# A change to a kernel

A Trainium2 kernel in raw Bass. Each change is traced through the code before it is run; then its result is given, and at the end why.

## The inputs

From the reference program:

~~~python
kernel_name = 'mk_rec_standalone_d1_rec_r8_a6b401'
~~~

The reference program's inputs, by name, type and shape:

~~~text
r_input_ids: int32 [512, 64]
L0_rec_item_emb: float32 [25001, 64]
L0_rec_pos_emb: float32 [64, 64]
L0_rec_ln1_g: float32 [2, 64]
L0_rec_ln1_b: float32 [2, 64]
L0_rec_Wq: float32 [2, 64, 64]
L0_rec_bq: float32 [2, 64]
L0_rec_Wk: float32 [2, 64, 64]
L0_rec_bk: float32 [2, 64]
L0_rec_Wv: float32 [2, 64, 64]
L0_rec_bv: float32 [2, 64]
L0_rec_ln2_g: float32 [2, 64]
L0_rec_ln2_b: float32 [2, 64]
L0_rec_W1: float32 [2, 64, 64]
L0_rec_b1: float32 [2, 64]
L0_rec_W2: float32 [2, 64, 64]
L0_rec_b2: float32 [2, 64]
L0_rec_lnf_g: float32 [64]
L0_rec_lnf_b: float32 [64]
L0_rec_out_item_emb: float32 [25000, 64]
~~~

## The kernel

This version passes the check below. Parts that the changes do not touch are left out, as marked.

~~~python
from contextlib import ExitStack
import concourse.bass as bass
from concourse import mybir
F32 = mybir.dt.float32
BF16 = mybir.dt.bfloat16
I32 = mybir.dt.int32
ALU = mybir.AluOpType
ACT = mybir.ActivationFunctionType
AX = mybir.AxisListType
P = 128
D = 64
EPS = 0.001
NEG = -2.0 ** 32
KEY_OFF = -2.0 ** 100
U = 4
J = 4
# ... lines 17 to 28 stand in the diff
    NITEMS = items_t.shape[1]
    B = out.shape[0]
    NROW = item_emb.shape[0]
    QL = B // 2
    LC = U * J * 2
    with ExitStack() as ctx:
        def sb(name, shape, dt=F32):
            return ctx.enter_context(nc.sbuf_tensor(name, shape, dt))
        def sem(name):
            return ctx.enter_context(nc.semaphore(name))
        banks = [ctx.enter_context(nc.psum_tensor(f"bank{i}", [P, 512], F32)) for i in range(8)]
        lo, hi = banks[:4], banks[4:]
        front = banks[:4]
        spare = banks[7]
        def back(stage, u):
            if stage == 0:
                return banks[4 + u]
            return banks[4 + ((stage - 1) * U + u) % 3]
        ident = sb("ident", [P, P])
        center = sb("center", [P, P])
# ... lines 49 to 64 stand in the diff
        bkrep = sb("bkrep", [P, W])
        ids_i = sb("ids_i", [P, n_tiles], I32)
        ids_f = sb("ids_f", [P, n_tiles])
        ids_n = sb("ids_n", [P, n_tiles])
        idx = sb("idx", [P, n_tiles], I32)
        idx_now = sb("idx_now", [P, U * T], I32)
        mask = sb("mask", [P, n_tiles])
        idl_i = sb("idl_i", [P, QL], I32)
        mlast = sb("mlast", [P, QL])
        emb = sb("emb", [P, U, W])
        seq = sb("seq", [P, U, W])
        seqT = sb("seqT", [P, U, W])
        KT = sb("KT", [P, U, W])
        V = sb("V", [P, U, W])
        xn = sb("xn", [P, U, W])
        xT = sb("xT", [P, U, W])
        QT = sb("QT", [P, U, W])
        att = sb("att", [P, U, W])
# ... lines 83 to 88 stand in the diff
        seq2 = sb("seq2", [P, U, W])
        stat = sb("stat", [P, U, T, 6])
# ... lines 91 to 97 stand in the diff
        QB = sb("QB", [P, U, ROWS])
        AB = sb("AB", [P, U, ROWS])
        s2 = sb("s2", [P, W])
        s2v = sb("s2v", [P, 4])
        PT2 = sb("PT2", [P, W])
        o2 = sb("o2", [P, P])
# ... lines 104 to 109 stand in the diff
        s_now = sem("s_now")
        s_gath = [sem(f"s_gath{u}") for u in range(U)]
        s_room = sem("s_room")
# ... lines 113 to 115 left out
        s_pre = sem("s_pre")
        s_m2 = sem("s_m2")
        s_mean = sem("s_mean")
# ... lines 119 to 125 stand in the diff
        p_K = sem("p_K")
        s_K = sem("s_K")
        p_V = sem("p_V")
# ... lines 129 to 131 left out
        p_xT = sem("p_xT")
# ... lines 133 to 138 left out
        s_exp = sem("s_exp")
        s_rec = sem("s_rec")
        s_inv = sem("s_inv")
        s_P = sem("s_P")
        p_PT = sem("p_PT")
        s_PT = sem("s_PT")
        p_z = sem("p_z")
        s_sq = sem("s_sq")
# ... lines 147 to 151 left out
        p_H = sem("p_H")
        s_H = sem("s_H")
        p_Y = sem("p_Y")
# ... lines 155 to 161 stand in the diff
        c_pc = sem("c_pc")
        c_cen = sem("c_cen")
        c_sq = sem("c_sq")
# ... lines 165 to 191 left out
        zr = xn[:, 0, 0:QL]
        zn = xn[:, 1, 0:QL]
        zx = xn[:, 2, 0:QL]
        zh = xn[:, 3, 0:QL]
        zy = att[:, 0, 0:QL]
        zt = x2T[:, 0, 0:QL]
        qml = att[:, 1, 0:QL]
        FT = att[:, 2, :]
# ... lines 200 to 204 left out
        NB = 500
        NC = 1000
        CH = NITEMS // NC
# ... lines 208 to 210 left out
        irem = [seqT[:, 0:2, :].rearrange("p a b -> p (a b)")[:, 0:NC],
                seqT[:, 2:4, :].rearrange("p a b -> p (a b)")[:, 0:NC]]
# ... lines 213 to 237 left out
        def tiles(buf, u):
            return buf[:, u, :].rearrange("p (t f) -> p t f", f=D)
        def spread(small):
            return small.unsqueeze(2).broadcast_to([P, T, D])
        n_const = [0]
        n_prep = [0]
        @block.sync
        def _(sp):
# ... lines 246 to 252 stand in the diff
            load(center[:, :], center_c)
# ... lines 254 to 265 stand in the diff
            sp.wait_ge(e_go, 1)
            for c in range(2):
                for h in range(2):
                    sp.dma_start(it32[c][D * h:D * h + D, :],
                                 items_t[:, c * NC:c * NC + NC]).then_inc(i_load[c], 16)
            def step(c2, k, more):
                c = c2 * 2 + k
                if more:
                    sp.wait_ge(i_rem, c + 1)
                    sp.wait_ge(i_hi, c + 1)
                    for h in range(2):
                        sp.dma_start(it32[k][D * h:D * h + D, :],
                                     items_t[:, bass.ds((c + 2) * NC, NC)]).then_inc(i_load[k], 16)
                for t in range(NT):
                    sp.wait_ge(o_even, (c * NT + t) + 1)
                    sp.wait_ge(o_odd, (c * NT + t) + 1)
                    sp.dma_start(out[P * t:P * t + P, bass.ds(c * NC, NC)],
                                 ost[k * NT + t]).then_inc(o_st[k], 16)
            with sp.Fori(0, (CH - 3) // 2) as c2:
                step(c2, 0, True)
                step(c2, 1, True)
            last = (CH - 3) // 2
            step(last, 0, True)
            step(last, 1, False)
            step(last + 1, 0, False)
            for k in range(2):
                sp.wait_ge(o_st[k], 16 * NT * ((CH + 1 - k) // 2))
        @block.gpsimd
        def _(pool):
            pool.memset(wbd[:, :, :], 0.0).then_inc(s_zero, 1)
            pool.memset(QB[:, :, :], 0.0).then_inc(s_zero, 1)
            def gather(i, u):
                if u == 0:
                    if not isinstance(i, int) or i > 0:
                        for v in range(U):
                            pool.wait_ge(s_gath[v], i * (16 * T))
                    pool.tensor_copy(idx_now[:, :], idx[:, bass.ds(i * (U * T), U * T)]).then_inc(s_now, 1)
                    pool.wait_ge(s_now, i + 1)
                if not isinstance(i, int) or i > 0:
                    pool.wait_ge(s_raw, (i - 1) * U + u + 1)
                pool.sem_inc(s_room, 1)
                for t in range(T):
                    pool.indirect_dma_start(
                        out=emb[:, u, D * t:D * t + D], out_offset=None, in_=item_emb,
                        in_offset=bass.IndirectOffsetOnAxis(ap=idx_now[:, u * T + t:u * T + t + 1], axis=0),
# ... lines 311 to 321 stand in the diff
            def prep(ins):
# ... lines 323 to 338 stand in the diff
                a, b = D * h, D * h + D
                blk = wbd[a:b, WV0, a:b]
# ... lines 341 to 346 stand in the diff
            prep(dve.tensor_copy(bv3[:, 0, :], bvr[:, :]))
            prep(dve.tensor_tensor(bvr[:, :], bvr[:, :], bv3[:, 0, :], ALU.subtract))
            prep(dve.tensor_copy(bv3[:, 1, :], bvr[:, :]))
            prep(dve.tensor_tensor(bvr[:, :], bvr[:, :], bv3[:, 1, :], ALU.subtract))
            prep(dve.tensor_copy(bv3[:, 2, :], bvr[:, :]))
            rows = bv_rows[:, :].rearrange("p (t f) -> p t f", f=D)
            part = [bv3[:, k, :].unsqueeze(1).broadcast_to([P, T, D]) for k in range(3)]
            prep(dve.tensor_scalar(rows, part[0], ident[:, 0:1], None, ALU.mult))
            for k in (1, 2):
                prep(dve.scalar_tensor_tensor(out=rows, in0=part[k], scalar=ident[:, k:k + 1], in1=rows,
                                              op0=ALU.mult, op1=ALU.add))
            prep(dve.memset(ones3[:, :], 1.0))
            prep(dve.memset(bkrep[:, :], 0.0))
            prep(dve.tensor_scalar(bkrep[:, :], bkrep[:, :], v1(BK1), None, ALU.add))
            causal_b = causal[:, :].unsqueeze(1).broadcast_to([P, T, D])
            pos_b = pos2[:, :].unsqueeze(1).broadcast_to([P, T, D])
            RSQRT = 11
            PRE_CHAIN = 5 + RSQRT
            def rsqrt_chain(step, v, y, t):
                step(dve.tensor_scalar(y.bitcast(I32), v.bitcast(I32), 1, None, ALU.logical_shift_right))
                step(dve.tensor_scalar(y.bitcast(I32), y.bitcast(I32), -1.0, RSQRT_MAGIC, ALU.mult, ALU.add))
                for _ in range(3):
                    step(dve.tensor_tensor(t, v, y, ALU.mult))
                    step(dve.scalar_tensor_tensor(out=t, in0=t, scalar=-0.5, in1=y, op0=ALU.mult, op1=ALU.mult))
                    step(dve.scalar_tensor_tensor(out=y, in0=t, scalar=1.5, in1=y, op0=ALU.add, op1=ALU.mult))
            def flat(k):
                return st[:, k, :, :].rearrange("p u t -> p (u t)")
            def pre_seq(i):
                for u in range(U):
                    n = i * U + u
                    m = mask[:, bass.ds(n * T, T)]
                    if not isinstance(i, int) or i > 0:
                        dve.wait_ge(p_seqT, (i - 1) * U + u + 1)
                    dve.wait_ge(s_gath[u], (i + 1) * (16 * T))
                    dve.tensor_tensor(tiles(seq, u), tiles(emb, u), pos_b, ALU.add).then_inc(s_raw, 1)
                    dve.wait_ge(s_raw, n + 1)
                    dve.tensor_tensor(tiles(seq, u), tiles(seq, u), spread(m), ALU.mult).then_inc(s_seq, 1)
            def pre_bn(i, u):
                dve.wait_ge(s_seq, i * U + u + 1)
                for t in range(T):
                    last = dve.bn_stats(stat[:, u, t, :], seq[:, u, D * t:D * t + D])
                last.then_inc(s_stat, 1)
            def pre_rstd(i):
# ... lines 390 to 397 left out
                step(dve.tensor_tensor(st[:, SUM, :, :], me, mo, ALU.add))
                step(dve.tensor_tensor(st[:, DIF, :, :], me, mo, ALU.subtract))
                step(dve.tensor_tensor(flat(DIF), flat(DIF), flat(DIF), ALU.mult))
                dve.tensor_tensor(st[:, TMP, :, :], Me, Mo, ALU.add).then_inc(s_m2, 1)
                dve.tensor_scalar(flat(MEAN), flat(SUM), 0.5, None, ALU.mult).then_inc(s_mean, 1)
                dve.wait_ge(s_m2, i + 1)
                step(dve.scalar_tensor_tensor(out=flat(TMP), in0=flat(DIF), scalar=D / 4.0, in1=flat(TMP),
                                              op0=ALU.mult, op1=ALU.add))
                step(dve.tensor_scalar(flat(VAR), flat(TMP), 1.0 / D, EPS, ALU.mult, ALU.add))
                rsqrt_chain(step, flat(VAR), flat(RSTD), flat(TMP))
            def pre_norm(i):
                dve.wait_ge(s_mean, i + 1)
                for u in range(U):
# ... lines 411 to 416 stand in the diff
                    dve.tensor_tensor(tiles(xn, u), tiles(xn, u), spread(st[:, RSTD, u, :]),
                                      ALU.mult).then_inc(s_xn, 1)
# ... lines 419 to 432 stand in the diff
                    dve.wait_ge(p_S, n + 1)
                    if not isinstance(i, int) or i > 0:
                        dve.wait_ge(p_PT, (i - 1) * U + u + 1)
                    sc = front[u][:, :].rearrange("p (t k) -> p t k", k=D)
                    dve.scalar_tensor_tensor(out=tiles(att, u), in0=sc, scalar=NEG, in1=causal_b,
                                             op0=ALU.max, op1=ALU.min).then_inc(s_S, 1)
# ... lines 439 to 455 stand in the diff
            def back_norm(i):
                k = [0]
                def step(ins):
# ... lines 459 to 462 left out
                step(dve.tensor_scalar(flat(VAR2), flat(SQ), 1.0 / D, EPS, ALU.mult, ALU.add))
                rsqrt_chain(step, flat(VAR2), flat(RSTD2), flat(TMP2))
                for u in range(U):
                    z = back(0, u)[:, :].rearrange("p (t f) -> p t f", f=D)
                    dve.tensor_tensor(tiles(zn_, u), z, spread(st[:, RSTD2, u, :]), ALU.mult).then_inc(s_zn, 1)
            def back_out(i):
                for u in range(U):
                    n = i * U + u
                    if not isinstance(i, int) or i > 0:
                        dve.wait_ge(c_pS, i)
                    dve.wait_ge(p_Y, n + 1)
                    dve.scalar_tensor_tensor(out=seq2T[:, u, :], in0=back(3, u)[:, :], scalar=v1(B20),
                                             in1=x2T[:, u, :], op0=ALU.add, op1=ALU.add).then_inc(s_seq2T, 1)
                dve.wait_ge(s_seq2T, i * U + U)
                cols = seq2T[:, :, :].rearrange("p u (c q) -> p u c q", q=D)[:, :, :, D - 1]
                dve.tensor_tensor(xl[:, 0, :].rearrange("p (u c) -> p u c", u=U), cols,
                                  mlast[:, bass.ds(i * LC, LC)].rearrange("p (u c) -> p u c", u=U),
                                  ALU.mult).then_inc(c_last, 1)
            def back_tokens(i):
                for u in range(U):
                    n = i * U + u
                    if not isinstance(i, int) or i > 0:
                        dve.wait_ge(c_pO, i)
                    dve.wait_ge(p_seq2, n + 1)
                    m = mask[:, bass.ds(n * T, T)]
# ... lines 488 to 498 stand in the diff
                dve.tensor_copy(xl[:, 1, :], spare[:, 0:LC]).then_inc(c_cen, 1)
                dve.wait_ge(c_cen, i + 1)
                dve.tensor_tensor(xl[:, 2, :], xl[:, 1, :], xl[:, 1, :], ALU.mult).then_inc(c_sq, 1)
            def last_norm(i):
# ... lines 503 to 508 left out
                step(dve.tensor_scalar(xl[:, 3, :], spare[:, 0:LC], EPS, None, ALU.add))
                rsqrt_chain(step, xl[:, 3, :], xl[:, 4, :], xl[:, 6, :])
                dve.tensor_tensor(xl[:, 5, :], xl[:, 1, :], xl[:, 4, :], ALU.mult).then_inc(c_xn, 1)
            def last_scores(i):
# ... lines 513 to 516 left out
                dve.tensor_reduce(s2v[:, 0:1], s2[:, :], AX.X, ALU.max, negate=True).then_inc(c_max, 1)
            def last_probs(i):
                dve.wait_ge(c_exp, i + 1)
                dve.reciprocal(s2v[:, 2:3], s2v[:, 1:2]).then_inc(c_inv, 1)
                dve.wait_ge(c_inv, i + 1)
                dve.tensor_scalar(s2[:, :], s2[:, :], s2v[:, 2:3], None, ALU.mult).then_inc(c_P, 1)
# ... lines 523 to 525 left out
            def last_store(i):
                dve.wait_ge(c_pOT, i + 1)
                src = spare[:, 0:P].rearrange("p (u m) -> p u m", u=U)
                for h in range(2):
                    a, b = D * h, D * h + D
                    last = dve.tensor_copy(OT[a:b, bass.ds(i * LC, LC)].rearrange("p (u c) -> p u c", u=U),
                                           src[a:b, :, 2 * J * h:2 * J * h + 2 * J])
                last.then_inc(c_OT, 1)
            def body(i, p, a, b, c):
# ... lines 535 to 553 left out
                if a:
                    front_qmask(i)
                    front_scores(i)
                if c:
                    last_attended(i - 2)
                if b:
# ... lines 560 to 572 stand in the diff
            pre_rstd(0)
            pre_norm(0)
            body(0, True, True, False, False)
            body(1, True, True, True, False)
            with dve.Fori(2, STEPS - 1) as i:
                body(i, True, True, True, True)
            body(STEPS - 1, False, True, True, True)
            body(STEPS, False, False, True, True)
            body(STEPS + 1, False, False, False, True)
# ... lines 582 to 585 left out
            def rsqrt():
                own(dve.reciprocal(zr, zr))
                own(dve.tensor_tensor(zt, zv, zr, ALU.mult))
                own(dve.tensor_tensor(zt, zt, zr, ALU.mult))
                own(dve.tensor_scalar(zt, zt, -0.5, 1.5, ALU.mult, ALU.add))
                own(dve.tensor_tensor(zr, zr, zt, ALU.mult))
            dve.wait_ge(c_OT, STEPS)
            dve.drain().then_inc(e_go, 1)
            dve.wait_ge(e_pe, 2)
            own(dve.tensor_scalar(qml, hi[1][:, 0:QL], 0.0, None, ALU.not_equal))
            own(dve.scalar_tensor_tensor(out=za, in0=hi[0][:, 0:QL], scalar=v1(BV1), in1=qml,
                                         op0=ALU.add, op1=ALU.mult))
            own(dve.tensor_tensor(za, za, XL[:, :], ALU.add))
# ... lines 599 to 601 left out
            dve.tensor_scalar(zv, lo[1][:, 0:QL], EPS, None, ALU.add).then_inc(e_var, 1)
            dve.wait_ge(e_act, 2)
            rsqrt()
            own(dve.tensor_tensor(zn, zc, zr, ALU.mult))
            dve.wait_ge(e_act, 3)
            dve.wait_ge(e_pe, 6)
            own(dve.scalar_tensor_tensor(out=zy, in0=lo[3][:, 0:QL], scalar=v1(B21), in1=zx,
                                         op0=ALU.add, op1=ALU.add))
            own(dve.tensor_tensor(zy, zy, mlast[:, :], ALU.mult))
# ... lines 611 to 613 left out
            dve.tensor_scalar(zv, hi[3][:, 0:QL], EPS, None, ALU.add).then_inc(e_var, 1)
# ... lines 615 to 659 left out
        def _(act):
            def front_copy(i, out, p_sem, s_sem, func=ACT.Copy, **kw):
                for u in range(U):
                    act.wait_ge(p_sem, i * U + u + 1)
                    act.activation(out[:, u, :], front[u][:, :], func, **kw).then_inc(s_sem, 1)
            def front_values(i):
                for u in range(U):
                    if not isinstance(i, int) or i > 0:
                        act.wait_ge(p_z, (i - 1) * U + u + 1)
                    act.wait_ge(p_V, i * U + u + 1)
                    act.activation(V[:, u, :], front[u][:, :], ACT.Copy).then_inc(s_V, 1)
            def front_koffT(i):
                act.wait_ge(p_koff, i + 1)
                act.activation(koffT[:, :], front[0][0:U * T, 0:P], ACT.Copy).then_inc(s_koffT, 1)
            def front_exp(i):
                for u in range(U):
                    act.wait_ge(s_max, i * U + u + 1)
                    for t in range(T):
                        blk = att[:, u, D * t:D * t + D]
                        last = act.activation(blk, blk, ACT.Exp, bias=st[:, NMAX, u, t:t + 1],
                                              accum_out=st[:, ESUM, u, t:t + 1])
                    last.then_inc(s_exp, 1)
            def back_copy(i, k, out, p_sem, s_sem, func, groups=range(U), **kw):
                for u in groups:
                    act.wait_ge(p_sem, i * U + u + 1)
                    act.activation(out[:, u, :], back(k, u)[:, :], func, **kw).then_inc(s_sem, 1)
# ... lines 686 to 688 left out
            def last_affine(i):
# ... lines 690 to 692 left out
                act.activation(XL[:, bass.ds(i * LC, LC)], xl[:, 5, :], ACT.Identity, bias=v1(LN1B1),
                               scale=v1(LN1G1)).then_inc(c_XL, 1)
            def last_query(i):
                act.wait_ge(c_pq, i + 1)
                for h in range(2):
                    a, b = D * h, D * h + D
                    last = act.activation(QB[a:b, :, 2 * J * h:2 * J * h + 2 * J],
                                          spare[a:b, 0:LC].rearrange("p (u c) -> p u c", u=U), ACT.Identity,
                                          bias=vec8[a:b, 1:2], scale=0.125)
                last.then_inc(c_QB, 1)
# ... lines 703 to 708 left out
                act.activation(s2[:, :], s2[:, :], ACT.Exp, bias=s2v[:, 0:1],
                               accum_out=s2v[:, 1:2]).then_inc(c_exp, 1)
            def last_turned(i):
# ... lines 712 to 729 stand in the diff
                if c:
                    last_keys(i - 2)
                if a:
                    front_koffT(i)
                if b:
                    back_copy(i - 1, 1, x2T, p_x2T, s_x2T, ACT.Identity, bias=v1(LN2B0), scale=v1(LN2G0))
                if a:
                    front_copy(i, xT, p_xT, s_xT, ACT.Identity, bias=v1(LN1B0), scale=v1(LN1G0))
                if c:
                    last_exp(i - 2)
                if b:
                    back_copy(i - 1, 2, HT, p_H, s_H, ACT.Relu, bias=v1(B10))
                if a:
                    front_copy(i, QT, p_Q, s_Q, ACT.Identity, bias=vec8[:, 0:1], scale=0.125)
                if c:
                    last_turned(i - 2)
                if a:
                    front_exp(i)
                    front_copy(i, PT, p_PT, s_PT)
            body(0, True, False, False)
            body(1, True, True, False)
            with act.Fori(2, STEPS) as i:
                body(i, True, True, True)
            body(STEPS, False, True, True)
            body(STEPS + 1, False, False, True)
            act.wait_ge(e_dve, 4)
            act.activation(zs, lo[0][:, 0:QL], ACT.Square).then_inc(e_act, 1)
# ... lines 757 to 763 left out
            act.activation(zs, hi[2][:, 0:QL], ACT.Square).then_inc(e_act, 1)
# ... lines 765 to 796 left out
        def _(pe):
            def mm(o, l, r, start=True):
                return pe.matmul(o, l, r, start=start, stop=True, skip_group_check=True)
            def turn(bank, src):
                for j in range(J):
                    last = pe.transpose(bank[:, P * j:P * j + P], src[:, P * j:P * j + P], ident[:, :])
                return last
            pe.wait_ge(s_prep, n_prep[0])
            pe.wait_ge(s_const, n_const[0])
            def front_seqT(i):
                for u in range(U):
                    n = i * U + u
                    if not isinstance(i, int) or i > 0:
                        pe.wait_ge(s_PT, (i - 1) * U + u + 1)
                    pe.wait_ge(s_seq, n + 1)
                    turn(front[u], seq[:, u, :]).then_inc(p_seqT, 1)
            def front_keys(i):
                for u in range(U):
                    pe.wait_ge(s_seqT, i * U + u + 1)
                    mm(front[u][:, :], wbd[:, WK0, :], seqT[:, u, :]).then_inc(p_K, 1)
            def front_values(i):
                for u in range(U):
                    pe.wait_ge(s_K, i * U + u + 1)
                    mm(front[u][:, :], ones3[:, :], bv_rows[0:3, :])
                    for j in range(J):
                        last = mm(front[u][:, P * j:P * j + P], seqT[:, u, P * j:P * j + P], wbd[:, WV0, :], False)
                    last.then_inc(p_V, 1)
            def front_koffT(i):
                pe.wait_ge(s_V, i * U + 1)
                pe.wait_ge(s_koff, i + 1)
                pe.transpose(front[0][0:U * T, 0:P], koff[:, :], ident[:, :]).then_inc(p_koff, 1)
            def front_xT(i):
                pe.wait_ge(s_koffT, i + 1)
                for u in range(U):
                    n = i * U + u
                    pe.wait_ge(s_V, n + 1)
                    pe.wait_ge(s_xn, n + 1)
                    turn(front[u], xn[:, u, :]).then_inc(p_xT, 1)
            def front_query(i):
# ... lines 836 to 850 stand in the diff
                    for h in range(2):
                        a, b = D * h, D * h + D
                        for c in range(T):
# ... lines 854 to 861 stand in the diff
                if u < U - 1:
                    pe.wait_ge(before, i * U + u + 2)
                else:
                    pe.wait_ge(same, i * U + 1)
            def back_hidden(i):
                for u in range(U):
                    back_room(i, u, s_x2T, s_H)
                    pe.wait_ge(s_x2T, i * U + u + 1)
                    mm(back(2, u)[:, :], wbd[:, W10, :], x2T[:, u, :]).then_inc(p_H, 1)
            def back_out(i):
                for u in range(U):
                    back_room(i, u, s_H, s_seq2T)
                    pe.wait_ge(s_H, i * U + u + 1)
                    mm(back(3, u)[:, :], wbd[:, W20, :], HT[:, u, :]).then_inc(p_Y, 1)
            def last_weighted(i):
                pe.wait_ge(c_QB, i + 1)
                mm(spare[:, 0:P], wbd[:, WKT1, :], QB[:, :, :].rearrange("p u c -> p (u c)")).then_inc(c_pa, 1)
            def last_scores(i):
                pe.wait_ge(c_kT, i + 1)
                for j in range(J):
                    mm(spare[:, P * j:P * j + P], sel2[:, P * j:P * j + P], koffT2[:, :], j == 0)
                mm(spare[:, :], QB[:, :, :].rearrange("p u c -> p (u c)"), bkrep[:, :], False)
                for u in range(U):
                    last = mm(spare[ROWS * u:ROWS * u + ROWS, :], AB[:, u, :], seq2T[:, u, :], False)
                last.then_inc(c_pS, 1)
# ... lines 887 to 889 left out
            def last_attend(i):
                pe.wait_ge(c_PT, i + 1)
                for u in range(U):
                    for j in range(J):
                        last = mm(spare[ROWS * u:ROWS * u + ROWS, 0:P],
                                  PT2[:, P * j + ROWS * u:P * j + ROWS * u + ROWS],
                                  seq2[:, u, P * j:P * j + P], j == 0)
                last.then_inc(c_pO, 1)
            def last_back(i):
                pe.wait_ge(c_O, i + 1)
                pe.transpose(spare[:, 0:P], o2[:, :], ident[:, :]).then_inc(c_pOT, 1)
            def back_z(i, groups):
# ... lines 902 to 908 stand in the diff
                    for j in range(J):
                        mm(back(0, u)[:, P * j:P * j + P], xT[:, u, P * j:P * j + P], center[:, :], j == 0)
                    for s in range(2):
                        a, b = D * s, D * s + D
                        for t in range(T):
                            last = mm(back(0, u)[a:b, D * t:D * t + D], PT[a:b, u, D * t:D * t + D],
                                      V[a:b, u, D * t:D * t + D], False)
                    last.then_inc(p_z, 1)
            def back_x2T(i):
                for u in range(U):
# ... lines 919 to 921 left out
                    turn(back(1, u), zn_[:, u, :]).then_inc(p_x2T, 1)
            def back_tokens(i):
                for u in range(U):
# ... lines 925 to 938 stand in the diff
                pe.wait_ge(c_last, i + 1)
                mm(spare[:, 0:LC], center[:, :], xl[:, 0, :]).then_inc(c_pc, 1)
            def last_var(i):
                pe.wait_ge(c_sq, i + 1)
                mm(spare[:, 0:LC], mean_m[:, :], xl[:, 2, :]).then_inc(c_pv, 1)
            def last_query(i):
                pe.wait_ge(c_x, i + 1)
                mm(spare[:, 0:LC], wbd[:, WQ1, :], xl[:, 7, :]).then_inc(c_pq, 1)
            def last_keys(i, b):
# ... lines 948 to 950 left out
                    pe.wait_ge(c_AB, i + 1)
                pe.wait_ge(s_koff2, i + 1)
                pe.transpose(spare[0:U * T, 0:P], koff2[:, :], ident[:, :]).then_inc(c_pk, 1)
# ... lines 954 to 967 stand in the diff
                if c:
                    last_keys(i - 2, b)
                if a:
# ... lines 971 to 978 left out
                    back_hidden(i - 1)
                if a:
                    front_query(i)
# ... lines 982 to 988 stand in the diff
                if b:
                    back_out(i - 1)
                if c:
# ... lines 992 to 1002 stand in the diff
                body(i, True, True, True)
            body(STEPS, False, True, True)
            body(STEPS + 1, False, False, True)
            pe.wait_ge(c_OT, STEPS)
            mm(hi[0][:, 0:QL], wbd[:, WV1, :], OT[:, :]).then_inc(e_pe, 1)
            mm(hi[1][:, 0:QL], mean_m[:, :], XL[:, :]).then_inc(e_pe, 1)
            pe.wait_ge(e_dve, 3)
            mm(lo[0][:, 0:QL], center[:, :], za).then_inc(e_pe, 1)
            pe.wait_ge(e_act, 1)
            mm(lo[1][:, 0:QL], mean_m[:, :], zs).then_inc(e_pe, 1)
            pe.wait_ge(e_act, 3)
            mm(lo[2][:, 0:QL], wbd[:, W11, :], zx).then_inc(e_pe, 1)
            pe.wait_ge(e_act, 4)
            mm(lo[3][:, 0:QL], wbd[:, W21, :], zh).then_inc(e_pe, 1)
            pe.wait_ge(e_dve, 12)
            mm(hi[2][:, 0:QL], center[:, :], zy).then_inc(e_pe, 1)
            pe.wait_ge(e_act, 5)
            mm(hi[3][:, 0:QL], mean_m[:, :], zs).then_inc(e_pe, 1)
            pe.wait_ge(f_split, 1)
            def product(c, k, first):
                pe.wait_ge(i_xy, c + 1)
                for t in range(NT):
                    for half in range(2):
# ... lines 1026 to 1030 left out
                        mm(b[:, 0:NB], f_hi[:, P * t:P * t + P], xs)
                        mm(b[:, 0:NB], f_mid[:, P * t:P * t + P], xs, False)
                        last = mm(b[:, 0:NB], f_hl[:, P * t:P * t + P], ys, False)
                        last.then_inc(i_mm, 1)
            product(0, 0, True)
            with pe.Fori(0, CH // 2) as c2:
                product(c2 * 2 + 1, 1, False)
                product(c2 * 2 + 2, 0, False)
def kernel(r_input_ids, L0_rec_item_emb, L0_rec_pos_emb, L0_rec_ln1_g, L0_rec_ln1_b, L0_rec_Wq, L0_rec_bq,
# ... lines 1040 to 1044 left out
    a = lambda x: np.ascontiguousarray(x)
    ids = np.asarray(r_input_ids)
    nb = ids.shape[0]
    groups = nb // (2 * T)
    g1, b1_, bq, bk, bv = (np.asarray(x) for x in (L0_rec_ln1_g, L0_rec_ln1_b, L0_rec_bq, L0_rec_bk, L0_rec_bv))
    g2, b2_, f1, f2 = (np.asarray(x) for x in (L0_rec_ln2_g, L0_rec_ln2_b, L0_rec_b1, L0_rec_b2))
    wq, wk, wv, w1, w2 = (np.asarray(x) for x in (L0_rec_Wq, L0_rec_Wk, L0_rec_Wv, L0_rec_W1, L0_rec_W2))
    vec_list = [g1[0], b1_[0], bq[0], bk[0], g2[0], b2_[0], f1[0], f2[0],
                g1[1], b1_[1], bq[1], bv[1], g2[1], b2_[1], f1[1], f2[1],
                np.asarray(L0_rec_lnf_g), np.asarray(L0_rec_lnf_b), bk[1]]
    w_list = [wq[0], wk[0], wv[0], w1[0], w2[0], wq[1], wk[1].T, wv[1], w1[1], w2[1]]
    f = np.float32
    eye = np.eye(P, dtype=f)
    blocks = np.kron(np.eye(2, dtype=f), np.ones((D, D), f))
    q = np.arange(P) % D
    causal = np.where(np.arange(D)[None, :] <= q[:, None], f(3e38), f(NEG)).astype(f)
    sel1 = np.zeros((U, T, U, J, 2, D), f)
    sel2 = np.zeros((U, T, J, U, ROWS), f)
    diag2 = np.full((U, ROWS, J, 2, D), f(3e38), f)
    for u in range(U):
        for j in range(J):
            for h in range(2):
                sel1[u, 2 * j + h, u, j, h, :] = 1
                for jj in range(J):
                    for s in range(2):
                        m = (h * J + jj) * 2 + s
                        sel2[u, 2 * j + h, j, u, m] = 1
# ... lines 1072 to 1075 left out
    arrays = {
        "ids_tok": a(ids.reshape(-1, P).T),
        "ids_last": a(ids[:, -1].reshape(groups, J, 2, 2).transpose(2, 0, 1, 3).reshape(2, -1)),
        "item_emb": a(L0_rec_item_emb),
        "vecs": a(np.stack(vec_list, 1)),
# ... lines 1081 to 1086 stand in the diff
        "mean_c": (blocks / D).astype(f),
        "causal_c": causal,
        "diag2_c": diag2.reshape(P, W),
        "sel1_c": sel1.reshape(U * T, -1),
        "sel2_c": sel2.reshape(U * T, -1),
# ... lines 1092 to 1096 left out
    build(nc, *args, out)
    r = run_bass_kernel_spmd(nc, [arrays], core_ids=[0])
    return r.results[0]["scores_out"]
~~~

## The check

Each version is built for the chip and then run in the instruction-level simulator with its race detector on. The run must end, and the outputs must be finite and agree with the reference within bounds. A version can fail by a data race, a semaphore race, a deadlock, NaN or inf, wrong values, a read of memory that it has not written, or a refusal by the build. The simulator fills memory that was never written with NaN and refuses most reads of bytes that still belong to an earlier tile.

## Change 1, to the kernel above

~~~diff
--- before.py
+++ after.py
@@ -17,12 +17,12 @@
 W = J * P
 T = 2 * J
 RSQRT_MAGIC = float(0x5F3759DF)
-(VAR, RSTD, TMP, SUM, DIF, MEAN, NMAX, ESUM, INV, QMASK, SQ, VAR2, RSTD2, TMP2, NST) = range(15)
+(VAR, RSTD, TMP, SUM, DIF, MEAN, NMAX, ESUM, INV, XSUM, QMASK, SQ, VAR2, RSTD2, TMP2, KSUM, NST) = range(17)
 ROWS = 32
 (LN1G0, LN1B0, BQ0, BK0, LN2G0, LN2B0, B10, B20,
  LN1G1, LN1B1, BQ1, BV1, LN2G1, LN2B1, B11, B21, LNFG, LNFB, BK1, NVEC) = range(20)
 WQ0, WK0, WV0, W10, W20, WQ1, WKT1, WV1, W11, W21, NW = range(11)
-def build(nc, ids_tok, ids_last, item_emb, vecs, weights, pos, bv_row, items_t,
+def build(nc, ids_tok, ids_last, item_emb, vecs, weights, pos, bv_row, ln_rows, items_t,
           ident_c, center_c, mean_c, causal_c, diag2_c, sel1_c, sel2_c, out):
     n_tiles = ids_tok.shape[1]
     STEPS = n_tiles // (U * T)
@@ -49,16 +49,16 @@
         mean_m = sb("mean_m", [P, P])
         causal = sb("causal", [P, D])
         diag2 = sb("diag2", [P, W])
-        sel1f = sb("sel1f", [U * T, U * J * P])
         sel1 = sb("sel1", [U * T, U * J * P], BF16)
-        sel2f = sb("sel2f", [U * T, J * P])
         sel2 = sb("sel2", [U * T, J * P], BF16)
         vec = sb("vec", [P, NVEC])
         vec8 = sb("vec8", [P, 2])
         wbd = sb("wbd", [P, NW, P])
-        wmean = sb("wmean", [P, 4])
+        wmean = sb("wmean", [P, 5])
         pos2 = sb("pos2", [P, D])
         bvr = sb("bvr", [P, D])
+        gain_row = sb("gain_row", [P, D])
+        bias_row = sb("bias_row", [P, D])
         bv3 = sb("bv3", [P, 3, D], BF16)
         bv_rows = sb("bv_rows", [P, W], BF16)
         ones3 = sb("ones3", [3, P], BF16)
@@ -83,6 +83,9 @@
         PT = sb("PT", [P, U, W])
         zq = sb("zq", [P, U, W])
         zn_ = sb("zn", [P, U, W])
+        xg = sb("xg", [P, U, W])
+        sel1f = zq[0:U * T, :, :].rearrange("p u w -> p (u w)")
+        sel2f = zn_[0:U * T, 0, :]
         x2T = sb("x2T", [P, U, W])
         HT = sb("HT", [P, U, W])
         seq2T = sb("seq2T", [P, U, W])
@@ -91,7 +94,6 @@
         st = sb("st", [P, NST, U, T])
         koff = sb("koff", [P, U * T])
         koffT = sb("koffT", [U * T, P], BF16)
-        ksum2 = sb("ksum2", [P, U * T])
         koff2 = sb("koff2", [P, U * T])
         koffT2 = sb("koffT2", [U * T, P], BF16)
         xl = sb("xl", [P, 8, LC])
@@ -104,6 +106,7 @@
         XL = sb("XL", [P, QL])
         OT = sb("OT", [P, QL])
         s_const = sem("s_const")
+        s_ids = sem("s_ids")
         s_zero = sem("s_zero")
         s_prep = sem("s_prep")
         s_idx = sem("s_idx")
@@ -119,7 +122,8 @@
         s_shift = sem("s_shift")
         s_koff = sem("s_koff")
         s_xn = sem("s_xn")
-        p_qsum = sem("p_qsum")
+        s_xg = sem("s_xg")
+        s_xsum = sem("s_xsum")
         s_qm = sem("s_qm")
         p_seqT = sem("p_seqT")
         s_seqT = sem("s_seqT")
@@ -155,7 +159,6 @@
         s_seq2T = sem("s_seq2T")
         p_seq2 = sem("p_seq2")
         s_seq2 = sem("s_seq2")
-        p_ksum2 = sem("p_ksum2")
         s_ksum2 = sem("s_ksum2")
         s_koff2 = sem("s_koff2")
         c_last = sem("c_last")
@@ -246,7 +249,7 @@
             def load(dst, src):
                 sp.dma_start(dst, src).then_inc(s_const, 16)
                 n_const[0] += 16
-            load(ids_i[:, :], ids_tok)
+            sp.dma_start(ids_i[:, :], ids_tok).then_inc(s_ids, 16)
             for h in range(2):
                 load(idl_i[D * h:D * h + D, :], ids_last[h:h + 1, :].broadcast_to([D, QL]))
             load(ident[:, :], ident_c)
@@ -254,12 +257,14 @@
             load(mean_m[:, :], mean_c)
             load(causal[:, :], causal_c)
             load(diag2[:, :], diag2_c)
-            load(sel1f[:, :], sel1_c)
-            load(sel2f[:, :], sel2_c)
+            load(sel1f, sel1_c)
+            load(sel2f, sel2_c)
             for h in range(2):
                 load(vec[D * h:D * h + D, :], vecs)
                 load(pos2[D * h:D * h + D, :], pos)
             load(bvr[:, :], bv_row.broadcast_to([P, D]))
+            load(gain_row[:, :], ln_rows[0:1, :].broadcast_to([P, D]))
+            load(bias_row[:, :], ln_rows[1:2, :].broadcast_to([P, D]))
             sp.wait_ge(s_zero, 1)
             for h in range(2):
                 load(wbd[D * h:D * h + D, :, D * h:D * h + D], weights)
@@ -311,11 +316,26 @@
                     ).then_inc(s_gath[u], 16)
             pool.wait_ge(s_idx, 1)
             pool.wait_ge(s_zero, 2)
+            gain_b = gain_row[:, :].unsqueeze(1).broadcast_to([P, T, D])
+            def gained(i):
+                for u in range(U):
+                    if not isinstance(i, int) or i > 0:
+                        pool.wait_ge(s_xsum, (i - 1) * U + u + 1)
+                    pool.wait_ge(s_xn, i * U + u + 1)
+                    pool.tensor_tensor(tiles(xg, u), tiles(xn, u), gain_b, ALU.mult).then_inc(s_xg, 1)
             for u in range(U):
                 gather(0, u)
-            with pool.Fori(1, STEPS) as i:
+            gather(1, 0)
+            gather(1, 1)
+            pool.wait_ge(s_const, n_const[0])
+            gained(0)
+            gather(1, 2)
+            gather(1, 3)
+            with pool.Fori(2, STEPS) as i:
                 for u in range(U):
                     gather(i, u)
+                gained(i - 1)
+            gained(STEPS - 1)
         @block.vector
         def _(dve):
             step_no = n_prep
@@ -323,16 +343,17 @@
                 step_no[0] += 1
                 ins.then_inc(s_prep, 1)
                 dve.wait_ge(s_prep, step_no[0])
-            dve.wait_ge(s_const, n_const[0])
+            dve.wait_ge(s_ids, 16)
             prep(dve.tensor_copy(ids_f[:, :], ids_i[:, :]))
             prep(dve.tensor_scalar(mask[:, :], ids_f[:, :], float(NROW - 1), None, ALU.not_equal))
             prep(dve.tensor_scalar(ids_n[:, :], ids_f[:, :], 0.0, float(NROW), ALU.is_lt, ALU.mult))
             prep(dve.tensor_tensor(ids_f[:, :], ids_f[:, :], ids_n[:, :], ALU.add))
             prep(dve.tensor_scalar(ids_f[:, :], ids_f[:, :], 0.0, float(NROW - 1), ALU.max, ALU.min))
             dve.tensor_copy(idx[:, :], ids_f[:, :]).then_inc(s_idx, 1)
+            dve.wait_ge(s_const, n_const[0])
             prep(dve.tensor_scalar(mlast[:, :], idl_i[:, :], float(NROW - 1), None, ALU.not_equal))
-            prep(dve.tensor_copy(sel1[:, :], sel1f[:, :]))
-            prep(dve.tensor_copy(sel2[:, :], sel2f[:, :]))
+            prep(dve.tensor_copy(sel1[:, :], sel1f))
+            prep(dve.tensor_copy(sel2[:, :], sel2f))
             prep(dve.tensor_scalar(vec8[:, 0:1], v1(BQ0), 0.125, None, ALU.mult))
             prep(dve.tensor_scalar(vec8[:, 1:2], v1(BQ1), 0.125, None, ALU.mult))
             for h in range(2):
@@ -341,6 +362,7 @@
                 prep(dve.tensor_reduce(wmean[a:b, 0:1], blk, AX.X, ALU.add))
                 prep(dve.tensor_scalar(wmean[a:b, 1:2], wmean[a:b, 0:1], 1.0 / D, None, ALU.mult))
                 prep(dve.tensor_scalar(blk, blk, wmean[a:b, 1:2], None, ALU.subtract))
+            prep(dve.tensor_reduce(wmean[:, 4:5], bias_row[:, :], AX.X, ALU.add))
             prep(dve.tensor_reduce(wmean[:, 2:3], bvr[:, :], AX.X, ALU.add))
             prep(dve.tensor_scalar(wmean[:, 3:4], wmean[:, 2:3], 1.0 / D, None, ALU.mult))
             prep(dve.tensor_scalar(bvr[:, :], bvr[:, :], wmean[:, 3:4], None, ALU.subtract))
@@ -411,6 +433,7 @@
                     n = i * U + u
                     if not isinstance(i, int) or i > 0:
                         dve.wait_ge(p_xT, (i - 1) * U + u + 1)
+                        dve.wait_ge(s_xg, (i - 1) * U + u + 1)
                     dve.tensor_tensor(tiles(xn, u), tiles(seq, u), spread(st[:, MEAN, u, :]),
                                       ALU.subtract).then_inc(s_shift, 1)
                     dve.wait_ge(s_shift, n + 1)
@@ -419,14 +442,16 @@
                 dve.tensor_scalar(koff[:, :], flat(SUM), 0.0, KEY_OFF, ALU.is_equal, ALU.mult).then_inc(s_koff, 1)
             def front_qmask(i):
                 for u in range(U):
-                    dve.wait_ge(p_qsum, i * U + u + 1)
-                    nat = front[u][:, 0:T].rearrange("p (j h) -> p j h", h=2)
-                    scl = st[:, QMASK, u, :].rearrange("p (j s) -> p j s", s=2)
-                    for h in range(2):
-                        for s in range(2):
-                            last = dve.tensor_scalar(scl[D * h:D * h + D, :, s], nat[D * s:D * s + D, :, h],
-                                                     0.0, None, ALU.not_equal)
-                    last.then_inc(s_qm, 1)
+                    dve.wait_ge(s_xg, i * U + u + 1)
+                    dve.tensor_reduce(st[:, XSUM, u, :], tiles(xg, u), AX.X, ALU.add).then_inc(s_xsum, 1)
+                dve.wait_ge(s_xsum, i * U + U)
+                nat = st[:, XSUM, :, :].rearrange("p u (j h) -> p (u j) h", h=2)
+                scl = st[:, QMASK, :, :].rearrange("p u (j s) -> p (u j) s", s=2)
+                for h in range(2):
+                    for s in range(2):
+                        last = dve.tensor_scalar(scl[D * h:D * h + D, :, s], nat[D * s:D * s + D, :, h],
+                                                 wmean[D * s:D * s + D, 4:5], 0.0, ALU.add, ALU.not_equal)
+                last.then_inc(s_qm, 1)
             def front_scores(i):
                 for u in range(U):
                     n = i * U + u
@@ -439,17 +464,17 @@
                     dve.wait_ge(s_S, n + 1)
                     dve.tensor_reduce(st[:, NMAX, u, :], tiles(att, u), AX.X, ALU.max,
                                       negate=True).then_inc(s_max, 1)
-            def front_norm(i):
-                for u in range(U):
-                    n = i * U + u
-                    dve.wait_ge(s_exp, n + 1)
-                    dve.reciprocal(st[:, INV, u, :], st[:, ESUM, u, :]).then_inc(s_rec, 1)
-                    dve.wait_ge(s_rec, n + 1)
-                    dve.tensor_tensor(st[:, INV, u, :], st[:, INV, u, :], st[:, QMASK, u, :],
-                                      ALU.mult).then_inc(s_inv, 1)
-                    dve.wait_ge(s_inv, n + 1)
-                    dve.tensor_tensor(tiles(att, u), tiles(att, u), spread(st[:, INV, u, :]),
-                                      ALU.mult).then_inc(s_P, 1)
+            def front_norm(i, u):
+                n = i * U + u
+                dve.wait_ge(s_exp, n + 1)
+                dve.reciprocal(st[:, INV, u, :], st[:, ESUM, u, :]).then_inc(s_rec, 1)
+                dve.wait_ge(s_rec, n + 1)
+                dve.wait_ge(s_qm, i + 1)
+                dve.tensor_tensor(st[:, INV, u, :], st[:, INV, u, :], st[:, QMASK, u, :],
+                                  ALU.mult).then_inc(s_inv, 1)
+                dve.wait_ge(s_inv, n + 1)
+                dve.tensor_tensor(tiles(att, u), tiles(att, u), spread(st[:, INV, u, :]),
+                                  ALU.mult).then_inc(s_P, 1)
             def back_square_sum(i, u):
                 dve.wait_ge(s_sq, i * U + u + 1)
                 dve.tensor_reduce(st[:, SQ, u, :], tiles(zq, u), AX.X, ALU.add).then_inc(s_ss, 1)
@@ -488,11 +513,12 @@
                     dve.tensor_tensor(tiles(seq2, u), back(4, u)[:, :].rearrange("p (t f) -> p t f", f=D),
                                       spread(m), ALU.mult).then_inc(s_seq2, 1)
             def back_key_mask(i):
-                dve.wait_ge(p_ksum2, i + 1)
-                dve.tensor_tensor(ksum2[:, :], back(5, 0)[:, 0:U * T], mask[:, bass.ds(i * (U * T), U * T)],
-                                  ALU.mult).then_inc(s_ksum2, 1)
+                for u in range(U):
+                    dve.wait_ge(s_seq2, i * U + u + 1)
+                    last = dve.tensor_reduce(st[:, KSUM, u, :], tiles(seq2, u), AX.X, ALU.add)
+                last.then_inc(s_ksum2, 1)
                 dve.wait_ge(s_ksum2, i + 1)
-                dve.tensor_scalar(koff2[:, :], ksum2[:, :], 0.0, KEY_OFF,
+                dve.tensor_scalar(koff2[:, :], flat(KSUM), 0.0, KEY_OFF,
                                   ALU.is_equal, ALU.mult).then_inc(s_koff2, 1)
             def last_centre(i):
                 dve.wait_ge(c_pc, i + 1)
@@ -560,13 +586,20 @@
                     back_out(i - 1)
                 if c:
                     last_store(i - 2)
+                if a:
+                    front_norm(i, 0)
                 if b:
                     back_tokens(i - 1)
+                if a:
+                    front_norm(i, 1)
+                if b:
                     last_centre(i - 1)
+                if a:
+                    front_norm(i, 2)
+                    front_norm(i, 3)
+                if b:
                     back_key_mask(i - 1)
                     last_norm(i - 1)
-                if a:
-                    front_norm(i)
             pre_seq(0)
             for u in range(U):
                 pre_bn(0, u)
@@ -712,18 +745,20 @@
                 act.wait_ge(c_pPT, i + 1)
                 act.activation(PT2[:, :], spare[:, :], ACT.Copy).then_inc(c_PT, 1)
             def body(i, a, b, c):
+                if a:
+                    front_copy(i, seqT, p_seqT, s_seqT)
                 if c:
                     last_affine(i - 2)
-                if a:
-                    front_copy(i, seqT, p_seqT, s_seqT)
+                if b:
+                    back_copy(i - 1, 0, zq, p_z, s_sq, ACT.Square, (0,))
                 if c:
                     last_query(i - 2)
                 if b:
-                    back_copy(i - 1, 0, zq, p_z, s_sq, ACT.Square, (0, 1))
+                    back_copy(i - 1, 0, zq, p_z, s_sq, ACT.Square, (1, 2))
                 if c:
                     last_weighted(i - 2)
                 if b:
-                    back_copy(i - 1, 0, zq, p_z, s_sq, ACT.Square, (2, 3))
+                    back_copy(i - 1, 0, zq, p_z, s_sq, ACT.Square, (3,))
                 if a:
                     front_copy(i, KT, p_K, s_K, ACT.Identity, bias=v1(BK0))
                     front_values(i)
@@ -836,15 +871,9 @@
                 for u in range(U):
                     pe.wait_ge(s_xT, i * U + u + 1)
                     mm(front[u][:, :], wbd[:, WQ0, :], xT[:, u, :]).then_inc(p_Q, 1)
-            def front_qsum(i):
+            def front_scores(i):
                 for u in range(U):
                     pe.wait_ge(s_Q, i * U + u + 1)
-                    for j in range(J):
-                        last = mm(front[u][:, 2 * j:2 * j + 2], xT[:, u, P * j:P * j + P], mean_m[:, 0:P:D], j == 0)
-                    last.then_inc(p_qsum, 1)
-            def front_scores(i):
-                for u in range(U):
-                    pe.wait_ge(s_qm, i * U + u + 1)
                     for j in range(J):
                         mm(front[u][:, P * j:P * j + P], sel1[:, (u * J + j) * P:(u * J + j) * P + P],
                            koffT[:, :], j == 0)
@@ -854,8 +883,8 @@
                             last = mm(front[u][a:b, D * c:D * c + D], QT[a:b, u, D * c:D * c + D],
                                       KT[a:b, u, D * c:D * c + D], False)
                     last.then_inc(p_S, 1)
-            def front_turn(i):
-                for u in range(U):
+            def front_turn(i, groups):
+                for u in groups:
                     pe.wait_ge(s_P, i * U + u + 1)
                     turn(front[u], att[:, u, :]).then_inc(p_PT, 1)
             def back_room(i, u, before, same):
@@ -902,7 +931,7 @@
                 for u in groups:
                     if not isinstance(i, int) or i > 0:
                         if u < U - 1:
-                            pe.wait_ge(s_ksum2, i)
+                            pe.wait_ge(s_seq2, i * U)
                         else:
                             pe.wait_ge(c_AB, i)
                     pe.wait_ge(s_PT, i * U + u + 1)
@@ -925,14 +954,6 @@
                     back_room(i, u, s_seq2T, s_seq2)
                     pe.wait_ge(s_seq2T, i * U + u + 1)
                     turn(back(4, u), seq2T[:, u, :]).then_inc(p_seq2, 1)
-            def back_sums(i):
-                pe.wait_ge(s_seq2, i * U + 2)
-                for u in range(U):
-                    for j in range(J):
-                        c = (u * J + j) * 2
-                        last = mm(back(5, 0)[:, c:c + 2], seq2T[:, u, P * j:P * j + P], mean_m[:, 0:P:D],
-                                  c == 0)
-                last.then_inc(p_ksum2, 1)
             def last_centre(i):
                 if not isinstance(i, int) or i > 0:
                     pe.wait_ge(c_OT, i)
@@ -954,14 +975,16 @@
             def body(i, a, b, c):
                 if a:
                     front_seqT(i)
+                if b:
+                    back_z(i - 1, (0,))
                 if c:
                     last_query(i - 2)
                 if b:
-                    back_z(i - 1, (0, 1))
+                    back_z(i - 1, (1, 2))
                 if c:
                     last_weighted(i - 2)
                 if b:
-                    back_z(i - 1, (2, 3))
+                    back_z(i - 1, (3,))
                 if a:
                     front_keys(i)
                     front_values(i)
@@ -982,7 +1005,6 @@
                 if c:
                     last_turn(i - 2)
                 if a:
-                    front_qsum(i)
                     front_scores(i)
                 if c:
                     last_attend(i - 2)
@@ -992,11 +1014,14 @@
                     last_back(i - 2)
                 if b:
                     back_tokens(i - 1)
+                if a:
+                    front_turn(i, (0, 1))
+                if b:
                     last_centre(i - 1)
-                    back_sums(i - 1)
+                if a:
+                    front_turn(i, (2, 3))
+                if b:
                     last_var(i - 1)
-                if a:
-                    front_turn(i)
             body(0, True, False, False)
             body(1, True, True, False)
             with pe.Fori(2, STEPS) as i:
@@ -1081,6 +1106,7 @@
         "weights": a(np.stack(w_list, 1)),
         "pos": a(L0_rec_pos_emb),
         "bv_row": a(bv[0:1]),
+        "ln_rows": a(np.stack([g1[0], b1_[0]])),
         "items_t": a(np.asarray(L0_rec_out_item_emb).T),
         "ident_c": eye,
         "center_c": (eye - blocks / D).astype(f),
~~~

### Trace

1. Hunks in order.
 - Constants: XSUM and KSUM join the `st` rows; `build` gains `ln_rows`.
 - Allocations: `sel1f` and `sel2f` become views of `zq` and `zn_`; `wmean` widens to 5; `gain_row`, `bias_row` and `xg` are new; `ksum2` goes.
 - Semaphores: `s_ids`, `s_xg`, `s_xsum` added; `p_qsum`, `p_ksum2` removed.
 - SP: the ids load counts on `s_ids`; two row loads are added.
 - Pool: `gained` is added and gathers are re-ordered around it.
 - DVE prep: early `s_ids` wait, then the `s_const` wait; one added reduce into `wmean[:, 4:5]`.
 - DVE body: `pre_norm` gains an `s_xg` wait; `front_qmask` and `back_key_mask` work from SBUF; `front_norm` is split by u and interleaved.
 - ACT: `seqT` copies come first; squares are grouped (0),(1,2),(3).
 - PE: `front_qsum` and `back_sums` go; `back_z` and `front_turn` are split; two waits change.
 - Host: `ln_rows` added.

2. Do names and sizes hold? VAR=0 … INV=8, XSUM=9, QMASK=10, SQ=11, VAR2=12, RSTD2=13, TMP2=14, KSUM=15, NST=16: 17 names for `range(17)`. Per partition, `xg` adds 8192 bytes, the rows 512, `st` 256, `wmean` 4; removed are 8192, 2048 and 128. Space shrinks. `"ln_rows"` follows `"bv_row"` in both the dictionary and the signature.

3. Do the staging views collide? `zq[0:32]` flattens to 4·512 = 2048 columns, equal to U·J·P; `zn_[0:32, 0, :]` has 512 = J·P. The DMAs write them and the prep copies read them after `dve.wait_ge(s_const, n_const[0])`. ACT first writes `zq` after `p_z`, and PE issues nothing before `pe.wait_ge(s_prep, n_prep[0])`, a count that includes both copies. `zn_` is written later on DVE itself. No overlap in time.

4. Startup. `s_ids` has one DMA, so 16 means landed, as the Trainium skill's DMA page requires. Everything before the `s_const` wait uses ids only. `mlast`, `sel1` and `bias_row` reads come after it. Pool waits `s_const` before `gained(0)`, which covers `gain_row`; `n_const[0]` is complete because the sync block is traced first.

5. Can Pool and DVE lock? First trips: gather(0,·) runs; gather(1,0) needs all `s_gath` at 16·8 = 128 and `s_raw` ≥ 1; gather(1,1) needs 2. `pre_seq(0)` gives 4 without gather 1. `gained(0)` needs `s_xn` 1..4, given by `pre_norm(0)`, which precedes `body(0)`. Trip i=2: gather(2,u) needs `s_raw` ≥ 5+u from `pre_seq(1)`, which needs gather 1 (issued) and `p_seqT` ≥ u+1. `gained(1)` needs `s_xsum` ≥ u+1 from `front_qmask(0)` and `s_xn` ≥ 5+u from `pre_norm(1)`. `pre_norm(1)` waits `s_xg` ≥ u+1, already given by `gained(0)`. In general `gained(k)` stands behind gather(k+1), which needs only `pre_seq(k)`; no wait reaches `front_qmask(k)`. The last `gained(STEPS-1)` has no gather in front. The call positions of the `pre_` functions are left out, but the flags of `body(STEPS-1, False, …)` fit one step ahead. No cycle appears.

6. Are `xn` and `xg` ordered? Pool reads `xn` after `s_xn`; DVE overwrites it only after `dve.wait_ge(s_xg, (i - 1) * U + u + 1)`. DVE reads `xg` after `s_xg`; Pool rewrites after `s_xsum`. The epilogue's `zr = xn[...]` writes follow the `s_xg` wait in `front_qmask(STEPS-1)` on the same engine. Pool's operands are all SBUF, which it may use, and each core reads its own partitions.

7. `front_qmask`. The `(u j)` merge has strides 8 and 2 with four j: one step of 2, count 16. Input and pointer scalar both start at partition D·s, so the quadrants agree. `dve.wait_ge(s_xsum, i * U + U)` covers the reduces, since DVE is FIFO. QMASK is read only after `dve.wait_ge(s_qm, i + 1)`. Is the previous QMASK still being read when rewritten? `front_norm(i-1, 3)` waits `s_inv` after that read, so it is over.

8. Is the value right? The query is gain·xn + bias, so its sum is sum(gain·xn) + sum(bias); `wmean[:, 4:5]` holds the latter unscaled. A masked row has xn = 0 and gives exactly the bias sum. Could rounding turn a live row to zero? Only if gains are flat and bias zero; the inputs are not printed, and the old sum met the same test in another order. A small risk remains. For keys, `seq2` is already masked, so its row sum is zero in the same rows as the old product.

9. Waits lost with `front_qsum`: PE's `s_qm` guarded the DVE read of front[u], which no longer exists. `front_scores` now waits `s_Q`, ACT's completed read of that bank, so scores neither overwrite nor collide. `koffT` was awaited in `front_xT`.

10. Waits lost with `back_sums`: it used back(5,0) = banks[4+16%3] = banks[5]. Its users are gone. back(4,u) sits in banks 4, 5, 6, 4; `back_z` for u<3 writes 4, 5, 6 after `pe.wait_ge(s_seq2, i * U)`, meaning all four token reads of the previous group. u=3 is banks[7] and keeps `c_AB`. `seq2T` stays protected by `c_pS`.

11. Does the interleaving hang, for trip i? PE: `back_tokens(i-1)`, turn(0,1), `last_centre`, turn(2,3), `last_var`. DVE: norm 0, `back_tokens`, norm 1, `last_centre`, norm 2 and 3, key mask, `last_norm`. PE token u=3 needs `s_seq2` for u=0, behind norm 0, which needs `s_exp`. ACT's `front_exp` needs `s_max` and the earlier `last_turned`, neither behind PE's tokens. Turn(0,1) needs norms 0 and 1, the latter after tokens only. DVE `last_centre` needs `c_pc`, after turn(0,1). Turn(2,3) needs norms 2 and 3, after `c_pc`. `last_var` needs `c_sq`, given before. The chain advances.

12. ACT and PE match at the top: seqT, z0, query, z(1,2), weighted, z3 in both. `last_affine` behind the seqT copies needs only PE's `front_seqT(i)`, which waits `s_PT(i-1)` and `s_seq(i)` from the previous trip. z2 and z0 only move earlier, while last-query and z(3) keep their producers. DVE's hidden lines 535–553 would meet squares no later than a chain independent of them allows.

13. `back_key_mask` waits each `s_seq2`, then `s_ksum2` before reading KSUM; four reduces write disjoint columns. FIFO completion makes the last increment sufficient.

14. Weighing: no printed line fails. The riskiest new access is Pool's read of `xn` beside DVE's next rewrite, closed by the `s_xg` wait in `pre_norm`. Remaining doubt is hidden DVE order and the exact-zero test. A pass is forecast.

Verdict before the run: it passes the check (chance of passing: 83 in 100).

### Result

The version passed the check.

## Why change 1 passed

A near version failed with a data race:

~~~text
RaceCondition: Single-core race (core 0)
WRITE(xn) without proper synchronization with prior op READ(xn) which is Pool instruction #58, but this WRITE is only synchronized with Pool instructions through #40.
Prior Instruction I-394 :  PL TensorTensor wait:S[s_xn]>=1 out=[dt.float32@xg_set:[[2048, 128], [1, 512]]] in=[dt.float32@xn_set:[[2048, 128], [1, 512]], dt.float32@gain_row_set:[[64, 128], [0, 8], [1, 64]]] op=AluOpType.mult  update:S[s_xg]++1
[cut]
~~~

From that version to this one:

~~~diff
--- before.py
+++ after.py
@@ -434,4 +434,5 @@
                     if not isinstance(i, int) or i > 0:
                         dve.wait_ge(p_xT, (i - 1) * U + u + 1)
+                        dve.wait_ge(s_xg, (i - 1) * U + u + 1)
                     dve.tensor_tensor(tiles(xn, u), tiles(seq, u), spread(st[:, MEAN, u, :]),
                                       ALU.subtract).then_inc(s_shift, 1)
~~~

The easiest place to break was the buffer `xn`, which now has a second reader. `gained` on Pool runs `pool.tensor_tensor(tiles(xg, u), tiles(xn, u), gain_b, ALU.mult)`, while `pre_norm` on DVE rewrites `xn` one step later. The older wait, `dve.wait_ge(p_xT, (i - 1) * U + u + 1)`, covers only PE's transpose and says nothing of Pool. The line that holds is `dve.wait_ge(s_xg, (i - 1) * U + u + 1)`: the increment rides on the Pool multiply itself, so it marks that read as finished.

The near version lacks exactly this line. Its message names the read I-394, Pool #58, with `wait:S[s_xn]>=1`: the first multiply of `gained(0)`, u = 0. The WRITE was ordered only through Pool #40. Its instruction is cut; likely it is the subtract of `pre_norm(1)`, u = 0, where the restored wait is `s_xg` ≥ 1. `front_qmask` also waits on `s_xg`, but the message shows that this write was not behind that wait.

The deciding rule, that engines run independently and only semaphores order them, is the Trainium skill's and is what the message enforces. The near version on a chip: not run.

The trace in hindsight. The forecast was right, and step 6 decided it with the `s_xg` wait.

Step 5, "which needs only `pre_seq(k)`", is false: gather(k+1, 0) also waits for every `s_gath` at (k+1)·128 and for `s_now`. Those come from Pool's own earlier work, so no cycle follows.

Step 6, "on the same engine", is unsupported: `dve.reciprocal(zr, zr)` reads `zr` behind an `e_act` wait and before any printed DVE write of it, so its first epilogue write is likely ACT's. ACT's printed epilogue stands behind `act.wait_ge(e_dve, 4)`, which DVE's epilogue evidently feeds, so the order still holds.

Step 8, "Only if gains are flat and bias zero", is false: any gained sum that cancels the bias sum exactly would do it.

Step 12, "needs only PE's `front_seqT(i)`", is false: `last_affine` also reads `xl[:, 5, :]`, which DVE's `last_norm` writes.

Steps 5 and 12 rested on left-out DVE body lines, and step 8 on unprinted inputs. The pass settles those doubts for this run in the simulator, not for other inputs or the chip.

To carry over. When a change gives a buffer a reader on another engine, check that the buffer's next writer is ordered after that read has finished, by a wait that covers it directly or through other engines; here the wait on the older reader did not cover it.
